# A change to a kernel

A Trainium2 kernel in raw Bass. Each change is traced through the code before it is run; then its result is given, and at the end why.

## The inputs

The reference program's inputs, by name, type and shape:

~~~text
x: float32 [1250, 768]
src: int32 [41250]
dst: int32 [41250]
L0_gnn_W: float32 [768, 768]
L0_gnn_b: float32 [768]
L1_gnn_W1: float32 [768, 1024]
L1_gnn_a_src1: float32 [4, 256]
L1_gnn_a_dst1: float32 [4, 256]
L1_gnn_b1: float32 [1024]
L1_gnn_g1: float32 [1024]
L1_gnn_be1: float32 [1024]
L1_gnn_Wr1: float32 [768, 1024]
L1_gnn_br1: float32 [1024]
L1_gnn_W2: float32 [1024, 768]
L1_gnn_a_src2: float32 [1, 768]
L1_gnn_a_dst2: float32 [1, 768]
L1_gnn_b2: float32 [768]
L1_gnn_g2: float32 [768]
L1_gnn_be2: float32 [768]
L1_gnn_Wr2: float32 [1024, 768]
L1_gnn_br2: float32 [768]
~~~

## The kernel

This version passes the check below. Parts that the changes do not touch are left out, as marked.

~~~python
from contextlib import ExitStack
import concourse.bass as bass
from concourse import mybir
P = 128
N = 1250
T = -(-N // P)
NP = T * P
LAST = N - (T - 1) * P
E = 41250
ET = -(-E // P)
D = 768
KD = D // P
H, HID = 4, 256
HC = H * HID
KH = HC // P
HS = HID + 2
XS = D + 2
WSCALE = 64.0
LN_EPS = 1e-5
SOFTMAX_EPS = 1e-16
SLOPE = 0.2
NEG_BIG = -3e38
WD = 32
NB = NP // WD
SUBS = P // WD
G = 10
GP = G // 2
ETP = -(-ET // G) * G
IOTAS = 8
TAIL = 3
G_SHIFT = 18
G_INVERSE = -(-2 ** G_SHIFT // G)
EG = -(-ET // P)
KS = 2 * NP
PAD_DST = 2000
RANGE_BIG = 1024.0
# ... lines 37 to 39 left out
PSLOTS = 5
ESLOTS = 3
E_BACK = [ESLOTS if k >= ESLOTS else T - max(j for j in range(T) if j % ESLOTS == k) + k for k in range(T)]
E_CREDIT = max(E_BACK)
EVICT_AT = 3
LN_AT, LN_STEP = 5, 7
TR_AFTER, LOW_AFTER = 3, 10
W2_AT = (17, 18, 19, 27, 28, 29, 30, 38)
WR1_AT = {5: (0,), 6: (1, 2), 7: (3,), 8: (4, 5)}
SHIFT_AT = 4
# ... lines 50 to 52 left out
KB = 1024
def gnn_program(nc, x, src, dst, W0, b0, W1, a_src1, a_dst1, b1, g1, be1, Wr1, br1,
                W2, a_src2, a_dst2, b2, g2, be2, Wr2, br2, out):
    dt = mybir.dt
    f32, f16, bf16, i32, i16, u16 = dt.float32, dt.float16, dt.bfloat16, dt.int32, dt.int16, dt.uint16
    ALU, AX, ACT = mybir.AluOpType, mybir.AxisListType, mybir.ActivationFunctionType
    ds = bass.ds
    bytes_of = {f32: 4, i32: 4, f16: 2, bf16: 2, i16: 2, u16: 2}
    with ExitStack() as ctx:
        def sem(name):
            return ctx.enter_context(nc.semaphore(name))
        ARENA = 207 * KB
        arena = ctx.enter_context(nc.sbuf_tensor("arena", [P, ARENA // 4], f32))
        psum = ctx.enter_context(nc.psum_tensor("psum", [P, 8 * 512], f32))
        def at(byte, shape, dtype, parts=P):
            n = 1
            for s in shape:
                n *= s
            size = n * bytes_of[dtype]
            assert byte % 4 == 0 and byte + size <= ARENA, (byte, shape)
            v = arena[0:parts, byte // 4:byte // 4 + -(-size // 4)]
            if dtype != f32:
                v = v.bitcast(dtype)
            v = v[:, 0:n]
            if len(shape) == 2:
                v = v.rearrange("p (a b) -> p a b", a=shape[0])
            elif len(shape) == 3:
                v = v.rearrange("p (a b c) -> p a b c", a=shape[0], b=shape[1])
            return v
        pos = 0
        def small(shape, dtype, parts=P):
            nonlocal pos
            v = at(pos, shape, dtype, parts)
            n = 1
            for s in shape:
                n *= s
            pos += -(-n * bytes_of[dtype] // 4) * 4
            return v
        ident = small([P], f32)
        ident_w = small([P + P - WD], f16)
        ident_h = ident_w[:, P - WD:]
        ones_h = small([2], f16)
        half = small([T], f32)
        flag_i = small([1], i32)
        over = small([1], f32)
        ones_f = small([1], f32)
        deg = small([T], f32)
        deg_hi = small([T], f32)
        dinv = small([T], f32)
        stats = small([2, 6], f32)
        mv = small([2], f32)
        veps = small([1], f32)
        rstd = small([1], f32)
# ... lines 106 to 111 left out
        asd = small([8, T], f32)
# ... lines 113 to 116 left out
        uv = small([8, T], f32)
# ... lines 118 to 126 left out
        assert pos <= 4 * KB, pos
        par_rows = at(4 * KB, [4, HC], f32)
        CT = at(20 * KB, [T, NP], u16)
        assert T * NP * 2 == 25 * KB
        assert 4 * ETP <= 16 * 10 * T and pos >= late_pos + 16 * 10 * T
        zero_h = at(125 * KB, [T * WD], f16)
        lo_s = at(late_pos, [2 * ETP], i16)
        key_s = at(88 * KB, [2 * ETP], i16)
        ring_key = [at(4 * KB + i * G * T * WD * 2, [GP, T * WD, 2], f16) for i in range(2)]
        ring_lo = [at(4 * KB + 2 * G * T * WD * 2, [GP, P, 2], f16), at(204 * KB, [GP, P, 2], f16)]
        lo_io = at(4 * KB + 2 * G * T * WD * 2 + G * P * 2, [P, 2], i16)
        key_io = at(90 * KB, [SUBS, T * WD, 2], i16)
        xt_hi = at(95 * KB, [KD, NP], f16)
# ... lines 140 to 169 left out
        x1t_hi = at(95 * KB, [KD, NP], f16)
        x1t_lo = at(110 * KB, [KD, NP], f16)
# ... lines 172 to 177 left out
        wr1_hi = at(126 * KB, [KD, HC], f16)
        wr1_lo = at(138 * KB, [KD, HC], f16)
        wstr1 = [at(150 * KB, [HC], f32), at(65 * KB + 256, [HC], f32)]
        as_row = [at(156 * KB, [NP], f32), at(161 * KB, [NP], f32)]
        junk = [at(166 * KB + 2560 * i, [NP], bf16) for i in range(2)]
        r_st = [at(172 * KB, [HC], f32), at(176 * KB, [HC], f32)]
# ... lines 184 to 218 left out
        def bank(i, n=512, parts=P):
            return psum[0:parts, 512 * i:512 * i + n]
# ... lines 221 to 226 left out
        p_rows = bank(1, P, 80)
        p_x = [psum[:, 1024 + 1024 * i:2048 + 1024 * i] for i in range(2)]
# ... lines 229 to 231 left out
        x1_d = nc.dram_tensor("x1_scratch", [T, P, D], f32).ap()
        r1_d = nc.dram_tensor("r1_scratch", [T, P, HC], f32).ap()
        r2_d = nc.dram_tensor("r2_scratch", [T, P, D], f32).ap()
        neg_d = nc.dram_tensor("neg_scratch", [P, T * NP], bf16).ap()
        as_d = nc.dram_tensor("as_scratch", [8 * NP], f32).ap()
        uv_d = nc.dram_tensor("uv_scratch", [8 * NP], f32).ap()
        as2_d = nc.dram_tensor("as2_scratch", [2 * NP], f32).ap()
        uv2_d = nc.dram_tensor("uv2_scratch", [2 * NP], f32).ap()
        def everywhere(row):
            return row.rearrange("(a n) -> a n", a=1).to_broadcast([P, row.shape[0]])
        S = {n: sem(n) for n in """
            pads edges iotas ident_ok keys_prep keys_tr tile_rows ranges_f ranges_t ranges_i key_shift
            keys_ready0 keys_ready1 keys_free0 keys_free1 blk_done ct_ok blk_free
            x_in0 x_in1 x_in2 x_in3 x_in4 x_in5 x_in6 x_in7 x_in8 x_in9 x_tr xt_hi_ok xt_lo_ok h_done h_read hs_hi_ok hs_lo_ok
            w_in0 w_in1 w_in2 w_in3 w_in4 w_in5 w_hi w_lo clo_ok deg_done dinv_ok over_ok flag_done flag_ok
            neg_tr neg_ok gcn_done gcn_read gcn_var gcn_rstd x1_ok x1_out
            x1_tr x1t_hi_ok x1t_lo_ok as_ok as_tr as_rows as_dram asr0 asr1 max_ok
            xl_done xl_read xl_ones r1_done r1_read r1_sb r1_out0 r1_out1 neg_out
            uv_free uv_ok uv_tr uv_rows uv_dram uvr0 uvr1 ex_ok g_ok pf_ok p_free rsum_ok att_read
            ln_var ln_rstd h1_ok h1_tr h1t_hi_ok h1t_lo_ok r_in0 r_in1
            as2_ok as2_tr as2_rows as2_dram asr2 neg_in
            xl2_done xl2_hi_ok xl2_lo_ok xl2_ones r2_done r2_sb r2_out0 r2_out1 xb_in0 xb_in1
            uv2_ok uv2_tr uv2_rows uv2_dram uvr2 ex2_ok g2_ok pf2_ok ph2_ok pl2_ok p2_free att2_read last_done
            ln2_var ln2_rstd r2_in0 r2_in1 r2_used out_ok out_dma
# ... lines 256 to 261 left out
            def steps_done(new=0):
                nonlocal here
                here += new
                return here + before
            def enter_loop(i, steps):
                nonlocal before
                outside = (here, before)
                before = before + i * steps
                return outside
            def leave_loop(outside, rounds, steps):
                nonlocal here, before
                assert here - outside[0] == steps, (here - outside[0], steps)
                here, before = outside[0] + rounds * steps, outside[1]
            return steps_done, enter_loop, leave_loop
        X1_ORDER = [s for i in range(T) for s in [("tr", t) for t in (2 * i, 2 * i + 1) if t < T] + [("xl", i)]]
        W_ROWS = [(W0, KD), (W1, KD), (Wr1, KD), (W2, KH), (Wr2, KH)]
        W_FIRST = [sum(k for _, k in W_ROWS[:i]) for i in range(5)]
        W_STAGE = [wst0, wst1, wstr1, wst2, wstr2]
        W_PARTS = [[[hi[:, k, :] for k in range(kn)], [lo[:, k, :] for k in range(kn)]]
# ... lines 281 to 283 left out
        def _(sp):
            full = ET - 1
            sp.wait_ge(S["pads"], 2)
            for a, b in ((src, src_i), (dst, dst_i)):
                sp.dma_start(b[:, 0:2, :], a[0:2 * P * P].rearrange("(g p e) -> p g e", g=2, p=P)).then_inc(S["edges"], 16)
                sp.dma_start(b[0:full - 2 * P, 2, :], a[2 * P * P:full * P].rearrange("(p e) -> p e", e=P)).then_inc(S["edges"], 16)
                sp.dma_start(b[full - 2 * P:full - 2 * P + 1, 2, 0:E - full * P],
                             a[full * P:E].rearrange("(p e) -> p e", p=1)).then_inc(S["edges"], 16)
            def weights(i, ks=None):
                for k in ks if ks is not None else range(W_ROWS[i][1]):
                    q = W_FIRST[i] + k
                    slots = len(W_STAGE[i])
                    before = q - (slots if k >= slots else 6)
                    if before >= 0:
                        sp.wait_ge(S["w_hi"], before + 1)
                        sp.wait_ge(S["w_lo"], before + 1)
                    sp.dma_start(W_STAGE[i][k % slots], W_ROWS[i][0][k * P:(k + 1) * P, :]).then_inc(S[f"w_in{q % 6}"], 16)
# ... lines 301 to 310 left out
            for t in range(T):
                sp.wait_ge(S["x1_ok"], t + 1)
                sp.dma_start(x1_d[t], x1_sb[:, t, :]).then_inc(S["x1_out"], 16)
            sp.wait_ge(S["neg_ok"], T)
            sp.dma_start(neg_d, neg.rearrange("p t n -> p (t n)")).then_inc(S["neg_out"], 16)
            sp.wait_ge(S["x1_out"], 16 * T)
            sp.wait_ge(S["x1_tr"], T)
            weights(2)
            def rows(c, h):
                sp.wait_ge(S["uv_free"], c * H + h + 1)
                for part in range(2):
                    sp.dma_start(uv_row[h % 2][part],
                                 everywhere(uv_d[(part * H + h) * NP + c * W1C:(part * H + h) * NP + (c + 1) * W1C])).then_inc(S[f"uvr{h % 2}"], 16)
            for t in range(T):
                if t == T - 1:
                    sp.wait_ge(S["uv_rows"], 1)
                    sp.dma_start(uv_d.rearrange("(r p) -> r p", p=P), rows_sb).then_inc(S["uv_dram"], 16)
                    sp.wait_ge(S["uv_dram"], 16)
                    rows(0, 0)
                    rows(0, 1)
                sp.wait_ge(S["r1_sb"], t + 1)
                sp.dma_start(r1_d[t], r_st[t % 2]).then_inc(S[f"r1_out{t % 2}"], 16)
            sp.wait_ge(S["r1_out0"], 16 * (T // 2))
            sp.wait_ge(S["r1_out1"], 16 * (T // 2))
            sp.wait_ge(S["uv_ok"], 1)
            def residual(t):
                if t >= 2:
                    sp.wait_ge(S["h1_ok"], t - 1)
                sp.dma_start(r_ld[t % 2], r1_d[t]).then_inc(S[f"r_in{t % 2}"], 16)
# ... lines 340 to 358 left out
            weights(4)
            sp.wait_ge(S["neg_out"], 16)
            sp.wait_ge(S["xl2_done"], T)
            sp.dma_start(neg2_a.rearrange("p t n -> p (t n)"), neg_d[:, 0:(T - 2) * NP]).then_inc(S["neg_in"], 16)
# ... lines 363 to 389 left out
        def _(pool):
# ... lines 391 to 396 left out
            for c in range(2):
                pool.iota(thr[:, c:c + 1], [[0, 1]], base=c * WD, channel_multiplier=WD,
                          allow_small_or_imprecise_dtypes=True).then_inc(S["iotas"], 1)
            pool.iota(t_io, [[1, EG * P]], base=0, **loose).then_inc(S["iotas"], 1)
            pool.memset(ident, 0.0).then_inc(S["ident_ok"], 1)
            pool.memset(ident_w, 0.0).then_inc(S["ident_ok"], 1)
            pool.wait_ge(S["ident_ok"], 2)
            for m, shift in ((ident, 0), (ident_w, P - WD)):
                pool.affine_select(out=m, in_=m, compare_op=ALU.not_equal, fill=1.0, base=shift,
                                   pattern=[[-1, P + shift]], channel_multiplier=1).then_inc(S["ident_ok"], 1)
            pool.memset(x_sb[:, T - 1, :], 0.0).then_inc(S["pads"], 1)
            pool.memset(zero_h, 0.0).then_inc(S["iotas"], 1)
            pool.memset(ones_h, 1.0).then_inc(S["iotas"], 1)
            pool.memset(ones_f, 1.0).then_inc(S["iotas"], 1)
            pool.memset(half, -0.5).then_inc(S["half_ok"], 1)
            def param(name, row, slot, n=HC):
                pool.dma_start(par_rows[:, slot, 0:n], everywhere(row)).then_inc(S[name], 16)
            flat = "h c -> (h c)"
            pool.wait_ge(S["blk_done"], NB)
            param("par_b0", b0, 2, D)
            param("par_br1", br1, 3)
# ... lines 418 to 421 left out
            pool.tensor_tensor(dinv, deg, half, ALU.pow).then_inc(S["dinv_ok"], 1)
            pool.sem_inc(S["gcn_rstd"], 1)
            with pool.Fori(0, T) as t:
                pool.wait_ge(S["gcn_var"], t + 1)
                pool.wait_ge(S["gcn_rstd"], t + 1)
                pool.tensor_tensor(rstd, veps, half[:, 0:1], ALU.pow).then_inc(S["gcn_rstd"], 1)
            pool.wait_ge(S["x1_ok"], T)
            param("par_b1", b1, 2)
            pool.wait_ge(S["neg_tr"], T)
            pool.wait_ge(S["w_lo"], W_FIRST[2])
            for pair in xl_pairs:
                pool.memset(pair[:, :, :, HID:HID + 2], 1.0).then_inc(S["xl_ones"], 1)
            pool.wait_ge(S["as_rows"], 1)
            pool.dma_start(as_d.rearrange("(r p) -> r p", p=P), rows_sb).then_inc(S["as_dram"], 16)
            pool.wait_ge(S["as_dram"], 16)
            for h in range(2):
                pool.dma_start(as_row[h % 2], everywhere(as_d[h * NP:(h + 1) * NP])).then_inc(S[f"asr{h % 2}"], 16)
            pool.wait_ge(S["par_br1"], 16)
            for t in range(T):
                pool.wait_ge(S["r1_read"], t + 3)
                pool.tensor_tensor(r_st[t % 2], r_st[t % 2], par_rows[:, 3, :], ALU.add).then_inc(S["r1_sb"], 1)
                if t == 3:
                    for h in (2, 3):
                        pool.wait_ge(S["max_ok"], 1)
                        pool.dma_start(as_row[h % 2], everywhere(as_d[h * NP:(h + 1) * NP])).then_inc(S[f"asr{h % 2}"], 16)
            param("par_g1", g1, 1)
            param("par_be1", be1, 0)
            pool.wait_ge(S["r1_sb"], T)
            param("par_a2s", a_src2.rearrange(flat), 3, D)
            param("par_a2d", a_dst2.rearrange(flat), 2, D)
            pool.sem_inc(S["ln_rstd"], 1)
            for t in range(T):
                pool.wait_ge(S["ln_var"], t + 1)
                pool.wait_ge(S["ln_rstd"], t + 1)
# ... lines 456 to 468 left out
            pool.wait_ge(S["as2_dram"], 16)
            pool.dma_start(as2_row, everywhere(as2_d[0:NP])).then_inc(S["asr2"], 16)
            pool.wait_ge(S["uv2_rows"], 1)
            pool.dma_start(uv2_d.rearrange("(r p) -> r p", p=P), rows_sb[0:2 * T]).then_inc(S["uv2_dram"], 16)
            pool.wait_ge(S["uv2_dram"], 16)
            for part, row in enumerate((u2_row, v2_row)):
                pool.dma_start(row, everywhere(uv2_d[part * NP:(part + 1) * NP])).then_inc(S["uvr2"], 16)
            pool.sem_inc(S["ln2_rstd"], 1)
            def root(n, js):
                pool.wait_ge(S["ln2_var"], n + 1)
                pool.wait_ge(S["ln2_rstd"], n + 1)
                pool.tensor_tensor(rstd2[:, js], veps2[:, js], half[:, js], ALU.pow).then_inc(S["ln2_rstd"], 1)
# ... lines 481 to 487 left out
        def _(pe):
            pe.wait_ge(S["ident_ok"], 4)
            pe.wait_ge(S["keys_prep"], 4)
            for g in range(EG):
# ... lines 492 to 499 left out
            def transposes(t):
                pe.wait_ge(S[f"x_in{t}"], 16)
                if t >= 2:
                    pe.wait_ge(S["h_read"], t - 1)
                else:
                    pe.wait_ge(S["ident_ok"], 4)
                for k in range(KD):
                    last = pe.transpose(p_out[t % 2][:, k * P:(k + 1) * P], x_sb[:, t, k * P:(k + 1) * P], ident)
                last.then_inc(S["x_tr"], 1)
            transposes(0)
            transposes(1)
            pe.wait_ge(S["ranges_f"], 1)
            for c in range(2):
                last = pe.matmul(p_rng[:, c * NB:(c + 1) * NB], span[:, c:c + 1], ident[0:NB, 0:NB], start=True, stop=True)
            last.then_inc(S["ranges_t"], 1)
            def product(o, lhs, rhs, t, kn, width, ks=None):
                for k in ks or range(kn):
                    for n, part in enumerate(lhs):
                        for m, w in enumerate(rhs[:2 - n]):
                            for a in range(0, width, 512):
                                b = min(a + 512, width)
                                ins = pe.matmul(o[:, a:b], part[:, k, ds(t * P, P)], w[:, k, a:b],
                                                start=(k == 0 and n == 0 and m == 0), stop=(k == kn - 1 and n == 1))
                return ins
            def project_nodes(t, ks):
                if 0 in ks:
                    pe.wait_ge(S["w_lo"], KD)
                    pe.wait_ge(S["xt_lo_ok"], t + 1)
                last = product(p_out[t % 2], (xt_hi, xt_lo), (w0_hi, w0_lo), t, KD, D, ks)
                if KD - 1 in ks:
                    last.then_inc(S["h_done"], 1)
            rounds = pe.alloc_register("pe_rounds")
            counts = [pe.alloc_register(f"pe_groups{i}") for i in range(2)]
            def count_block(b):
# ... lines 534 to 547 left out
                pe.matmul(p_c[slot][:, t * WD:(t + 1) * WD], ident_w[0:WD, P - WD - row:2 * P - WD - row], ident_h[0:WD, 0:WD],
                          start=False, stop=True).then_inc(S["blk_done"], 1)
            def degrees(t):
                for n, made in ((0, "blk_free"), (1, "clo_ok")):
                    pe.wait_ge(S[made], t + 1 if n else (t + 1) * SUBS)
                    for k in range(T):
                        c = c_lo[:, t, k, :] if n else c_hi[:, k, t * P:(t + 1) * P]
                        last = pe.matmul(p_deg[:, n * T + t:n * T + t + 1], c, ones_h[:, 0:1], start=(k == 0), stop=(k == T - 1))
                last.then_inc(S["deg_done"], 1)
# ... lines 557 to 579 left out
            with pe.Fori(0, T // 2) as i:
                for par in range(2):
                    t = i * 2 + par
                    pe.wait_ge(S["gcn_read"], t + 1)
                    def aggregate(counts, k, low=False):
                        for n, part in enumerate((hs_hi, hs_lo)):
                            for a, b in ((0, 512), (512, D)):
                                ins = pe.matmul(p_out[par][:, a:b], counts, part[:, k, a:b],
                                                start=(not low and k == 0 and n == 0),
                                                stop=(not low and k == T - 1 and n == 1))
                        return ins
                    for k in range(T - 1):
                        pe.wait_ge(S["hs_lo_ok"], k + 1)
                        aggregate(c_hi[:, k, ds(t * P, P)], k)
                    pe.wait_ge(S["hs_lo_ok"], T)
                    with pe.If_ne(big, 0):
                        for k in range(T):
                            aggregate(c_lo[:, ds(t, 1), k, :].rearrange("p a n -> p (a n)"), k, True)
                    aggregate(c_hi[:, T - 1, ds(t * P, P)], T - 1).then_inc(S["gcn_done"], 1)
            def masks():
                pe.wait_ge(S["gcn_read"], T + 2)
                for t in range(T):
                    if t >= 2:
                        pe.wait_ge(S["neg_ok"], t - 1)
                    for k in range(T):
                        last = pe.transpose(p_neg[t % 2][:, k * P:(k + 1) * P], c_hi[:, k, t * P:(t + 1) * P], ident_h)
                    last.then_inc(S["neg_tr"], 1)
                pe.wait_ge(S["neg_ok"], T)
            pe.wait_ge(S["gcn_read"], T + 1)
            pe.sem_inc(S["x1t_lo_ok"], 2)
            pe.sem_inc(S["xl_read"], 2)
            for what, t in X1_ORDER:
                if what == "tr":
                    pe.wait_ge(S["x1_ok"], t + 1)
                    pe.wait_ge(S["x1t_lo_ok"], t + 1)
                    for k in range(KD):
                        last = pe.transpose(p_tr[t % 2][:, k * P:(k + 1) * P], x1_sb[:, t, k * P:(k + 1) * P], ident)
                    last.then_inc(S["x1_tr"], 1)
                    if t == 1:
                        masks()
                else:
                    pe.wait_ge(S["w_lo"], W_FIRST[2])
                    pe.wait_ge(S["x1t_lo_ok"], t + 3)
                    pe.wait_ge(S["xl_read"], t + 1)
                    product(p_x[t % 2], (x1t_hi, x1t_lo), (w1_hi, w1_lo), t, KD, HC).then_inc(S["xl_done"], 1)
            pe.wait_ge(S["w_lo"], W_FIRST[3])
            pe.wait_ge(S["xl_read"], T + 2)
            pe.wait_ge(S["as_ok"], 1)
            pe.transpose(p_rows, asd.rearrange("p a t -> p (a t)"), ident).then_inc(S["as_tr"], 1)
            pe.sem_inc(S["r1_read"], 2)
            def r1_tile(t, par):
                pe.wait_ge(S["r1_read"], t + 1)
                product(p_x[par], (x1t_hi, x1t_lo), (wr1_hi, wr1_lo), t, KD, HC).then_inc(S["r1_done"], 1)
            with pe.Fori(0, T // 2 - 1) as i:
                r1_tile(i * 2, 0)
                r1_tile(i * 2 + 1, 1)
            r1_tile(T - 2, 0)
            pe.wait_ge(S["uv_ok"], 1)
            pe.transpose(p_rows, uv.rearrange("p a t -> p (a t)"), ident).then_inc(S["uv_tr"], 1)
            r1_tile(T - 1, 1)
            pe.wait_ge(S["uv_rows"], 1)
            pe.wait_ge(S["r1_read"], T + 2)
            pe.wait_ge(S["xl_ones"], 2)
            def product2(o, t, rhs):
                for k in range(KH):
                    for n, part in enumerate((h1t_hi[t], h1t_lo[t])):
                        for m, w in enumerate(rhs[:2 - n]):
                            for a, b in ((0, 512), (512, D)):
                                ins = pe.matmul(o[:, a:b], part[:, k, :], w[k][:, a:b],
                                                start=(k == 0 and n == 0 and m == 0), stop=(k == KH - 1 and n == 1))
                return ins
            def xl2_tile(t):
                pe.wait_ge(S["h1t_lo_ok"], t + 1)
                if t >= 2:
                    pe.wait_ge(S["xl2_lo_ok"], t - 1)
                product2(p_x[t % 2], t, W_PARTS[3]).then_inc(S["xl2_done"], 1)
            def h1_transposes(t):
                pe.wait_ge(S["h1_ok"], t + 1)
                if t:
                    pe.wait_ge(S["h1t_lo_ok"], t)
                for k in range(KH):
                    last = pe.transpose(p_h[:, k * P:(k + 1) * P], att[t][:, k * P:(k + 1) * P], ident)
                last.then_inc(S["h1_tr"], 1)
            def attend1(n):
                ch, k = n // T, n % T
                pe.wait_ge(S["pf_ok"], n + 1)
                for j in range(C1):
                    if k == 0 and ch:
                        pe.wait_ge(S["att_read"], (ch - 1) * C1 + j + 1)
                    last = pe.matmul(p_att[:, j, 0:HID + 1], pf[n % PSLOTS][:, j * P:(j + 1) * P],
                                     xl[ch % H][:, k, 0:HID + 1], start=(k == 0), stop=(k == T - 1))
                last.then_inc(S["p_free"], 1)
            for n in range(H * T):
                attend1(n)
            for n in range(H * T):
                attend1(H * T + n)
# ... lines 676 to 685 left out
            pe.wait_ge(S["as2_ok"], 1)
            pe.transpose(p_rows[0:2 * T], asd2, ident).then_inc(S["as2_tr"], 1)
            pe.sem_inc(S["r2_sb"], 2)
            for first, end in ((0, SHIFT_AT), (SHIFT_AT, T)):
                if first:
                    pe.wait_ge(S["uv2_ok"], 1)
                    pe.transpose(p_rows[0:2 * T], uv2, ident).then_inc(S["uv2_tr"], 1)
                for t in range(first, end):
                    pe.wait_ge(S["r2_sb"], t + 1)
                    product2(p_x[t % 2], t, W_PARTS[4]).then_inc(S["r2_done"], 1)
            pe.wait_ge(S["uv2_rows"], 1)
            pe.wait_ge(S["r2_sb"], T + 2)
            pe.wait_ge(S["xl2_ones"], 1)
            pe.sem_inc(S["att2_read"], 2)
            def attend(c, k, j):
                for m, (p, xl2, w) in enumerate(((pp_hi, xl2_hi, D + 1), (pp_hi, xl2_lo, D), (pp_lo, xl2_hi, D + 1))):
                    for a, b in ((0, 512), (512, w)):
                        ins = pe.matmul(psum[:, ds((c % 2) * 2048 + j * 1024 + a, b - a)],
                                        p[k % P2SLOTS][:, j * P:(j + 1) * P], xl2[:, k, a:b],
                                        start=(k == 0 and m == 0), stop=(k == T - 1 and m == 2))
                return ins
# ... lines 707 to 721 left out
        def _(act):
            awaited = act.alloc_register("awaited")
            def cast(out_, in_, signal, scale=1.0):
                act.activation(out_, in_, ACT.Copy, scale=scale).then_inc(signal, 1)
            def weights(i, ks=None):
                for k in ks if ks is not None else range(W_ROWS[i][1]):
                    q = W_FIRST[i] + k
                    act.wait_ge(S[f"w_in{q % 6}"], 16 * (q // 6 + 1))
                    cast(W_PARTS[i][0][k], W_STAGE[i][k % len(W_STAGE[i])], S["w_hi"], WSCALE)
            def xt_high(t):
                act.wait_ge(S["x_tr"], t + 1)
                cast(xt_hi[:, :, t * P:(t + 1) * P], p_out[t % 2].rearrange("p (k n) -> p k n", k=KD), S["xt_hi_ok"])
# ... lines 734 to 748 left out
            for t in range(T):
                act.activation(hs_hi[:, t, :], h_sb[:, t, :], ACT.Copy, scale=dinv[:, t:t + 1]).then_inc(S["hs_hi_ok"], 1)
            act.wait_ge(S["hs_lo_ok"], T)
            weights(1)
            for what, t in X1_ORDER:
                if what == "tr":
                    act.wait_ge(S["x1_tr"], t + 1)
                    cast(x1t_hi[:, :, t * P:(t + 1) * P], p_tr[t % 2].rearrange("p (k n) -> p k n", k=KD), S["x1t_hi_ok"])
                else:
                    weights(2, WR1_AT.get(t, ()))
            act.sem_inc(S["uv_free"], 2)
            for t in range(T):
                act.wait_ge(S["r1_done"], t + 1)
                act.wait_ge(S["xl_done"], T)
                if t >= 2:
                    act.wait_ge(S[f"r1_out{t % 2}"], 16 * (t // 2))
                cast(r_st[t % 2], p_x[t % 2], S["r1_read"], 1 / WSCALE)
            act.wait_ge(S["r1_done"], T)
            act.wait_ge(S["uv_ok"], 1)
            act.wait_ge(S["neg_out"], 16)
            def xl2_high(t):
                act.wait_ge(S["xl2_done"], t + 1)
                cast(xl2_hi[:, t, 0:D], p_x[t % 2][:, 0:D], S["xl2_hi_ok"], 1 / WSCALE)
            def h1_high(t):
                act.wait_ge(S["h1_tr"], t + 1)
                cast(h1t_hi[t], p_h.rearrange("p (k n) -> p k n", k=KH), S["h1t_hi_ok"])
            def evict(ch):
                act.wait_ge(S["rsum_ok"], ch + 1)
                for j in range(C1):
                    act.activation(att[ch // H * C1 + j][:, ch % H * HID:(ch % H + 1) * HID], p_att[:, j, 0:HID], ACT.Copy,
                                   scale=rsum[:, j:j + 1]).then_inc(S["att_read"], 1)
            def exps(n):
                ch, k, s = n // T, n % T, n % ESLOTS
                if k == EVICT_AT and ch:
                    evict(ch - 1)
                if k == 0:
                    act.wait_ge(S[f"uvr{ch % 2}"], (ch // 2 + 1) * 32)
                if n >= ESLOTS:
                    act.wait_ge(S["pf_ok"], n - ESLOTS + 1)
                for e, row, a in ((e1, uv_row[ch % 2][0], asd), (e2, uv_row[ch % 2][1], as_s)):
                    act.activation(e[s], row, ACT.Exp, bias=a[:, ch % H, k:k + 1]).then_inc(S["ex_ok"], 1)
            for n in range(H * T):
                exps(n)
            for n in range(H * T):
                if n in W2_AT:
                    k = W2_AT.index(n)
                    act.wait_ge(S["p_free"], (H + 1 + (k > 2) + (k == KH - 1)) * T)
                    weights(3, [k])
# ... lines 797 to 813 left out
                def high2(k):
                    act.reg_mov(awaited, c * T + k + 1 + E_CREDIT)
                    act.wait_ge(S["iotas"], IOTAS)
                    act.wait_ge(S["pf2_ok"], awaited)
                    act.reg_mov(awaited, c * T + k + 1)
                    act.wait_ge(S["iotas"], IOTAS)
                    act.wait_ge(S["p2_free"], awaited)
                    cast(pp_hi[k % P2SLOTS], ppf[k % ESLOTS], S["ph2_ok"])
# ... lines 822 to 831 left out
        def _(dve):
            steps_done, enter_loop, leave_loop = step_count()
            awaited = dve.alloc_register("awaited")
            def weights(i, ks=None):
                for k in ks if ks is not None else range(W_ROWS[i][1]):
                    q = W_FIRST[i] + k
                    dve.wait_ge(S[f"w_in{q % 6}"], 16 * (q // 6 + 1))
                    dve.wait_ge(S["w_hi"], q + 1)
                    dve.scalar_tensor_tensor(W_PARTS[i][1][k], W_STAGE[i][k % len(W_STAGE[i])], WSCALE, W_PARTS[i][0][k],
                                             ALU.mult, ALU.subtract).then_inc(S["w_lo"], 1)
# ... lines 842 to 903 left out
            def xt_low(t):
                dve.wait_ge(S["xt_hi_ok"], t + 1)
                cols = slice(t * P, (t + 1) * P)
                dve.tensor_tensor(xt_lo[:, :, cols], p_out[t % 2].rearrange("p (k n) -> p k n", k=KD), xt_hi[:, :, cols],
                                  ALU.subtract).then_inc(S["xt_lo_ok"], 1)
# ... lines 909 to 925 left out
                    def pairs(v, width):
                        return v[:, ds(g, G)].rearrange("p (a c) -> p a c", c=2).unsqueeze(2).to_broadcast([P, GP, width, 2])
# ... lines 928 to 932 left out
            def low_counts(t):
                dve.wait_ge(S["blk_free"], (t + 1) * SUBS)
                cols = slice(t * P, (t + 1) * P)
                dve.tensor_tensor(c_lo[:, t], CT[:, :, cols], c_hi[:, :, cols], ALU.subtract).then_inc(S["clo_ok"], 1)
# ... lines 937 to 967 left out
            def moments(y, width, signal):
                for m in range(2):
                    ins = dve.bn_stats(stats[:, m, :], y[:, m * width // 2:(m + 1) * width // 2])
                ins.then_inc(S["dve"], 1)
                dve.wait_ge(S["dve"], steps_done(1))
                dve.bn_aggr(mv, stats.rearrange("p a b -> p (a b)")).then_inc(S["dve"], 1)
                dve.wait_ge(S["dve"], steps_done(1))
                dve.tensor_scalar(veps, mv[:, 1:2], LN_EPS, None, ALU.add).then_inc(signal, 1)
            dve.wait_ge(S["par_b0"], 16)
            for t in range(T):
                xt, y = x_sb[:, t, :], y0[:, t % 2, :]
                dve.wait_ge(S["gcn_done"], t + 1)
                dve.scalar_tensor_tensor(y, p_out[t % 2], dinv[:, t:t + 1], xt, ALU.mult, ALU.add).then_inc(S["gcn_read"], 1)
                dve.wait_ge(S["gcn_read"], t + 3)
                dve.tensor_tensor(y, y, par_rows[:, 2, 0:D], ALU.add).then_inc(S["dve"], 1)
                dve.wait_ge(S["dve"], steps_done(1))
                moments(y, D, S["gcn_var"])
# ... lines 985 to 989 left out
            def masks():
                for t in range(T):
                    dve.wait_ge(S["neg_tr"], t + 1)
                    dve.tensor_scalar(neg[:, t, :], p_neg[t % 2], 0.0, NEG_BIG, ALU.is_equal, ALU.mult).then_inc(S["neg_ok"], 1)
            def max_as(row, col, t, out_, mask):
                dve.wait_ge(S["dve"], steps_done() - 1)
                dve.tensor_tensor_reduce(out=out_, in0=mask, in1=row, scale=1.0, scalar=NEG_BIG,
                                         op0=ALU.add, op1=ALU.max, accum_out=mx[:, col, t:t + 1]).then_inc(S["dve"], 1)
                steps_done(1)
            def project(t, heads, width, psum_, junk_, rows=(0, 1)):
                if t:
                    dve.wait_ge(S["dve"], steps_done())
                for j in range(2 * heads):
                    a = slice(j % heads * width, (j % heads + 1) * width)
                    ins = dve.tensor_tensor_reduce(out=junk_[:, j, :], in0=psum_[:, a], in1=par_rows[:, rows[j // heads], a], scale=1.0,
                                                   scalar=0.0, op0=ALU.mult, op1=ALU.add, accum_out=asd_w[:, j, t:t + 1])
                ins.then_inc(S["dve"], 1)
                steps_done(1)
            dve.wait_ge(S["par_a1s"], 16)
            dve.wait_ge(S["par_a1d"], 16)
            for what, t in X1_ORDER:
                if what == "tr":
                    dve.wait_ge(S["x1t_hi_ok"], t + 1)
                    dve.tensor_tensor(x1t_lo[:, :, t * P:(t + 1) * P], p_tr[t % 2].rearrange("p (k n) -> p k n", k=KD),
                                      x1t_hi[:, :, t * P:(t + 1) * P], ALU.subtract).then_inc(S["x1t_lo_ok"], 1)
                    if t == 1:
                        masks()
                else:
                    dve.wait_ge(S["xl_done"], t + 1)
                    project(t, H, HID, p_x[t % 2], a_junk)
                    if t == 0:
                        dve.wait_ge(S["par_b1"], 16)
                    for i, pair in enumerate(xl_pairs):
                        cols = slice(2 * i * HID, 2 * (i + 1) * HID)
                        ins = dve.scalar_tensor_tensor(pair[:, :, t, 0:HID], p_x[t % 2][:, cols].rearrange("p (h n) -> p h n", h=2), 1 / WSCALE,
                                                       par_rows[:, 2, cols].rearrange("p (h n) -> p h n", h=2), ALU.mult, ALU.add)
                    ins.then_inc(S["xl_read"], 1)
                    weights(2, WR1_AT.get(t, ()))
            dve.wait_ge(S["dve"], steps_done())
            dve.tensor_scalar(asd, asd_w, 1 / WSCALE, None, ALU.mult).then_inc(S["as_ok"], 1)
            dve.wait_ge(S["as_ok"], 1)
            dve.tensor_scalar(as_s, asd[:, 0:H, :], SLOPE, None, ALU.mult).then_inc(S["dve"], 1)
            dve.wait_ge(S["dve"], steps_done(1))
            dve.wait_ge(S["as_tr"], 1)
            dve.tensor_copy(rows_sb, p_rows).then_inc(S["as_rows"], 1)
            dve.wait_ge(S["xl_done"], T)
            for t in range(T):
                second = t // (T // 2)
                for h in range(2):
                    if t % (T // 2) == 0:
                        dve.wait_ge(S[f"asr{h}"], 16 * (1 + second))
                    for i in range(2):
                        max_as(as_row[h], 2 * second + h, t % (T // 2) * 2 + i, junk[i], neg[:, t % (T // 2) * 2 + i, :])
                if t == T // 2 - 1:
                    dve.wait_ge(S["dve"], steps_done())
                    dve.sem_inc(S["max_ok"], 1)
            dve.wait_ge(S["dve"], steps_done())
            def shifts(heads, signal):
                ad, z, m = asd[:, heads:2 * heads, :], zz[:, 0:heads, :], mm[:, 0:heads, :]
                dve.tensor_tensor(z, mx[:, 0:heads, :], ad, ALU.add).then_inc(S["dve"], 1)
                dve.wait_ge(S["dve"], steps_done(1))
                dve.scalar_tensor_tensor(m, z, SLOPE, z, ALU.mult, ALU.max).then_inc(S["dve"], 1)
                dve.wait_ge(S["dve"], steps_done(1))
                dve.tensor_tensor(uv[:, 0:heads, :], ad, m, ALU.subtract).then_inc(S["dve"], 1)
                dve.wait_ge(S["dve"], steps_done(1))
                dve.scalar_tensor_tensor(uv[:, heads:2 * heads, :], ad, SLOPE, m, ALU.mult, ALU.subtract).then_inc(signal, 1)
# ... lines 1056 to 1059 left out
            def xl2_low(t):
                dve.wait_ge(S["xl2_hi_ok"], t + 1)
                if t == 0:
                    dve.wait_ge(S["par_a2s"], 16)
                    dve.wait_ge(S["par_a2d"], 16)
                project(t, 1, D, p_x[t % 2], a2_junk, rows=(3, 2))
                dve.scalar_tensor_tensor(xl2_lo[:, t, 0:D], p_x[t % 2][:, 0:D], 1 / WSCALE, xl2_hi[:, t, 0:D],
                                         ALU.mult, ALU.subtract).then_inc(S["xl2_lo_ok"], 1)
            def sums(ch):
                dve.wait_ge(S["p_free"], (ch + 1) * T)
                dve.tensor_scalar(ssum, p_att[:, :, HID:HID + 1].rearrange("p j n -> p (j n)"), SOFTMAX_EPS, None, ALU.add).then_inc(S["dve"], 1)
                dve.wait_ge(S["dve"], steps_done(1))
                if ch:
                    dve.wait_ge(S["att_read"], ch * C1)
                dve.reciprocal(rsum, ssum).then_inc(S["rsum_ok"], 1)
# ... lines 1075 to 1088 left out
            def norm_start(t):
                y = att[t]
                dve.wait_ge(S["att_read"], (t // C1 * H + H - 1) * C1 + t % C1 + 1)
                moments(y, HC, S["ln_var"])
                dve.scalar_tensor_tensor(y, y, mv[:, 0:1], par_rows[:, 1, :], ALU.subtract, ALU.mult).then_inc(S["dve"], 1)
                steps_done(1)
            def norm_end(t):
                y = att[t]
                dve.wait_ge(S["ln_rstd"], t + 2)
                dve.wait_ge(S["dve"], steps_done())
                dve.scalar_tensor_tensor(y, y, rstd, par_rows[:, 0, :], ALU.mult, ALU.add).then_inc(S["dve"], 1)
                dve.wait_ge(S["dve"], steps_done(1))
                dve.wait_ge(S[f"r_in{t % 2}"], (t // 2 + 1) * 16)
                dve.scalar_tensor_tensor(y, y, 0.0, r_ld[t % 2], ALU.max, ALU.add).then_inc(S["h1_ok"], 1)
            def h1_low(t):
                dve.wait_ge(S["h1t_hi_ok"], t + 1)
                dve.tensor_tensor(h1t_lo[t], p_h.rearrange("p (k n) -> p k n", k=KH), h1t_hi[t], ALU.subtract).then_inc(S["h1t_lo_ok"], 1)
# ... lines 1106 to 1168 left out
                def low2(k):
                    dve.wait_ge(S["ph2_ok"], c * T + k + 1)
                    dve.tensor_tensor(pp_lo[k % P2SLOTS], ppf[k % ESLOTS], pp_hi[k % P2SLOTS], ALU.subtract).then_inc(S["pl2_ok"], 1)
# ... lines 1172 to 1234 left out
_INS = ["x", "src", "dst", "L0_gnn_W", "L0_gnn_b", "L1_gnn_W1", "L1_gnn_a_src1", "L1_gnn_a_dst1", "L1_gnn_b1",
        "L1_gnn_g1", "L1_gnn_be1", "L1_gnn_Wr1", "L1_gnn_br1", "L1_gnn_W2", "L1_gnn_a_src2", "L1_gnn_a_dst2",
        "L1_gnn_b2", "L1_gnn_g2", "L1_gnn_be2", "L1_gnn_Wr2", "L1_gnn_br2"]
def kernel(**inputs):
# ... lines 1239 to 1244 left out
    for name in _INS:
        a = _np.ascontiguousarray(inputs[name])
        arrays[f"in_{name}_dram"] = a
        args.append(nc.dram_tensor(f"in_{name}_dram", a.shape, _mybir.dt.from_np(a.dtype), kind="ExternalInput").ap())
    out = nc.dram_tensor("out_dram", (N, D), _mybir.dt.float32, kind="ExternalOutput").ap()
# ... lines 1250 to 1253 left out
~~~

## The check

Each version is built for the chip and then run in the instruction-level simulator with its race detector on. The run must end, and the outputs must be finite and agree with the reference within bounds. A version can fail by a data race, a semaphore race, a deadlock, NaN or inf, wrong values, a read of memory that it has not written, or a refusal by the build. The simulator fills memory that was never written with NaN and refuses most reads of bytes that still belong to an earlier tile. The race detector takes semaphore waits and drains, with what follows from them, as order. Queue order serves between TensorE's matmuls and transposes, except in the row-tile case below; on another engine it does not order a compute instruction's write after an earlier compute instruction's read, whatever the distance. It also counts as data races, when nothing orders them, two engines on one PSUM bank and 32-partition quadrant, reads included; two matmuls from different row tiles of one tiling mode into one bank and quadrant; and two Pool instructions in which different Q7 cores both read or both write the same 16 partitions, the cores being counted from each operand's start partition. A wait on an engine's compute instruction covers its earlier compute instructions. Most reads of SBUF or PSUM bytes last written under another tensor's name are refused, padding included.

## Change 1, to the kernel above

~~~diff
--- before.py
+++ after.py
@@ -96,6 +96,7 @@
         flag_i = small([1], i32)
         over = small([1], f32)
         ones_f = small([1], f32)
+        not_first = small([1], f32)
         deg = small([T], f32)
         deg_hi = small([T], f32)
         dinv = small([T], f32)
@@ -130,6 +131,9 @@
         assert T * NP * 2 == 25 * KB
         assert 4 * ETP <= 16 * 10 * T and pos >= late_pos + 16 * 10 * T
         zero_h = at(125 * KB, [T * WD], f16)
+        ones_row = at(125 * KB + 768, [P], f16, 2)
+        br1_parts = at(184 * KB, [HC], f16, 2)
+        br1_less = at(180 * KB, [HC], f32, 2)
         lo_s = at(late_pos, [2 * ETP], i16)
         key_s = at(88 * KB, [2 * ETP], i16)
         ring_key = [at(4 * KB + i * G * T * WD * 2, [GP, T * WD, 2], f16) for i in range(2)]
@@ -246,7 +250,7 @@
             w_in0 w_in1 w_in2 w_in3 w_in4 w_in5 w_hi w_lo clo_ok deg_done dinv_ok over_ok flag_done flag_ok
             neg_tr neg_ok gcn_done gcn_read gcn_var gcn_rstd x1_ok x1_out
             x1_tr x1t_hi_ok x1t_lo_ok as_ok as_tr as_rows as_dram asr0 asr1 max_ok
-            xl_done xl_read xl_ones r1_done r1_read r1_sb r1_out0 r1_out1 neg_out
+            xl_done xl_read xl_ones r1_done r1_read br1_ok r1_out0 r1_out1 neg_out
             uv_free uv_ok uv_tr uv_rows uv_dram uvr0 uvr1 ex_ok g_ok pf_ok p_free rsum_ok att_read
             ln_var ln_rstd h1_ok h1_tr h1t_hi_ok h1t_lo_ok r_in0 r_in1
             as2_ok as2_tr as2_rows as2_dram asr2 neg_in
@@ -322,13 +326,13 @@
                     sp.dma_start(uv_row[h % 2][part],
                                  everywhere(uv_d[(part * H + h) * NP + c * W1C:(part * H + h) * NP + (c + 1) * W1C])).then_inc(S[f"uvr{h % 2}"], 16)
             for t in range(T):
-                if t == T - 1:
+                if t == T - 2:
                     sp.wait_ge(S["uv_rows"], 1)
                     sp.dma_start(uv_d.rearrange("(r p) -> r p", p=P), rows_sb).then_inc(S["uv_dram"], 16)
                     sp.wait_ge(S["uv_dram"], 16)
                     rows(0, 0)
                     rows(0, 1)
-                sp.wait_ge(S["r1_sb"], t + 1)
+                sp.wait_ge(S["r1_read"], t + 1)
                 sp.dma_start(r1_d[t], r_st[t % 2]).then_inc(S[f"r1_out{t % 2}"], 16)
             sp.wait_ge(S["r1_out0"], 16 * (T // 2))
             sp.wait_ge(S["r1_out1"], 16 * (T // 2))
@@ -408,6 +412,8 @@
             pool.memset(zero_h, 0.0).then_inc(S["iotas"], 1)
             pool.memset(ones_h, 1.0).then_inc(S["iotas"], 1)
             pool.memset(ones_f, 1.0).then_inc(S["iotas"], 1)
+            pool.memset(ones_row, 1.0).then_inc(S["br1_ok"], 1)
+            pool.tensor_scalar(not_first, ident[:, 0:1], -1.0, None, ALU.add).then_inc(S["br1_ok"], 1)
             pool.memset(half, -0.5).then_inc(S["half_ok"], 1)
             def param(name, row, slot, n=HC):
                 pool.dma_start(par_rows[:, slot, 0:n], everywhere(row)).then_inc(S[name], 16)
@@ -425,6 +431,16 @@
                 pool.wait_ge(S["gcn_var"], t + 1)
                 pool.wait_ge(S["gcn_rstd"], t + 1)
                 pool.tensor_tensor(rstd, veps, half[:, 0:1], ALU.pow).then_inc(S["gcn_rstd"], 1)
+            pool.wait_ge(S["par_br1"], 16)
+            pool.wait_ge(S["br1_ok"], 2)
+            pool.tensor_scalar(par_rows[0:2, 3, :], par_rows[0:2, 3, :], WSCALE, None, ALU.mult).then_inc(S["br1_ok"], 1)
+            pool.wait_ge(S["br1_ok"], 3)
+            pool.wait_ge(S["hs_lo_ok"], T)
+            pool.tensor_copy(br1_parts, par_rows[0:2, 3, :]).then_inc(S["br1_ok"], 1)
+            pool.wait_ge(S["br1_ok"], 4)
+            pool.tensor_scalar(br1_less, br1_parts, not_first[0:2], None, ALU.mult).then_inc(S["br1_ok"], 1)
+            pool.wait_ge(S["br1_ok"], 5)
+            pool.tensor_tensor(br1_parts, br1_less, par_rows[0:2, 3, :], ALU.add).then_inc(S["br1_ok"], 1)
             pool.wait_ge(S["x1_ok"], T)
             param("par_b1", b1, 2)
             pool.wait_ge(S["neg_tr"], T)
@@ -436,17 +452,11 @@
             pool.wait_ge(S["as_dram"], 16)
             for h in range(2):
                 pool.dma_start(as_row[h % 2], everywhere(as_d[h * NP:(h + 1) * NP])).then_inc(S[f"asr{h % 2}"], 16)
-            pool.wait_ge(S["par_br1"], 16)
-            for t in range(T):
-                pool.wait_ge(S["r1_read"], t + 3)
-                pool.tensor_tensor(r_st[t % 2], r_st[t % 2], par_rows[:, 3, :], ALU.add).then_inc(S["r1_sb"], 1)
-                if t == 3:
-                    for h in (2, 3):
-                        pool.wait_ge(S["max_ok"], 1)
-                        pool.dma_start(as_row[h % 2], everywhere(as_d[h * NP:(h + 1) * NP])).then_inc(S[f"asr{h % 2}"], 16)
+            for h in (2, 3):
+                pool.wait_ge(S["max_ok"], 1)
+                pool.dma_start(as_row[h % 2], everywhere(as_d[h * NP:(h + 1) * NP])).then_inc(S[f"asr{h % 2}"], 16)
             param("par_g1", g1, 1)
             param("par_be1", be1, 0)
-            pool.wait_ge(S["r1_sb"], T)
             param("par_a2s", a_src2.rearrange(flat), 3, D)
             param("par_a2d", a_dst2.rearrange(flat), 2, D)
             pool.sem_inc(S["ln_rstd"], 1)
@@ -512,14 +522,14 @@
             for c in range(2):
                 last = pe.matmul(p_rng[:, c * NB:(c + 1) * NB], span[:, c:c + 1], ident[0:NB, 0:NB], start=True, stop=True)
             last.then_inc(S["ranges_t"], 1)
-            def product(o, lhs, rhs, t, kn, width, ks=None):
+            def product(o, lhs, rhs, t, kn, width, ks=None, begun=False):
                 for k in ks or range(kn):
                     for n, part in enumerate(lhs):
                         for m, w in enumerate(rhs[:2 - n]):
                             for a in range(0, width, 512):
                                 b = min(a + 512, width)
                                 ins = pe.matmul(o[:, a:b], part[:, k, ds(t * P, P)], w[:, k, a:b],
-                                                start=(k == 0 and n == 0 and m == 0), stop=(k == kn - 1 and n == 1))
+                                                start=(not begun and k == 0 and n == 0 and m == 0), stop=(k == kn - 1 and n == 1))
                 return ins
             def project_nodes(t, ks):
                 if 0 in ks:
@@ -623,22 +633,24 @@
                     pe.wait_ge(S["xl_read"], t + 1)
                     product(p_x[t % 2], (x1t_hi, x1t_lo), (w1_hi, w1_lo), t, KD, HC).then_inc(S["xl_done"], 1)
             pe.wait_ge(S["w_lo"], W_FIRST[3])
-            pe.wait_ge(S["xl_read"], T + 2)
-            pe.wait_ge(S["as_ok"], 1)
-            pe.transpose(p_rows, asd.rearrange("p a t -> p (a t)"), ident).then_inc(S["as_tr"], 1)
-            pe.sem_inc(S["r1_read"], 2)
-            def r1_tile(t, par):
-                pe.wait_ge(S["r1_read"], t + 1)
-                product(p_x[par], (x1t_hi, x1t_lo), (wr1_hi, wr1_lo), t, KD, HC).then_inc(S["r1_done"], 1)
-            with pe.Fori(0, T // 2 - 1) as i:
-                r1_tile(i * 2, 0)
-                r1_tile(i * 2 + 1, 1)
-            r1_tile(T - 2, 0)
-            pe.wait_ge(S["uv_ok"], 1)
-            pe.transpose(p_rows, uv.rearrange("p a t -> p (a t)"), ident).then_inc(S["uv_tr"], 1)
-            r1_tile(T - 1, 1)
+            pe.wait_ge(S["br1_ok"], 6)
+            for t in range(T):
+                o = p_x[t % 2]
+                if t < 2:
+                    pe.wait_ge(S["xl_read"], T + 1 + t)
+                else:
+                    pe.wait_ge(S["r1_read"], t - 1)
+                if t == T - 1:
+                    pe.wait_ge(S["uv_ok"], 1)
+                    pe.transpose(p_rows, uv.rearrange("p a t -> p (a t)"), ident).then_inc(S["uv_tr"], 1)
+                for a in (0, 512):
+                    pe.matmul(o[:, a:a + 512], ones_row, br1_parts[:, a:a + 512], start=True, stop=False)
+                product(o, (x1t_hi, x1t_lo), (wr1_hi, wr1_lo), t, KD, HC, range(KD // 2), True)
+                if t == 0:
+                    pe.wait_ge(S["as_ok"], 1)
+                    pe.transpose(p_rows, asd.rearrange("p a t -> p (a t)"), ident).then_inc(S["as_tr"], 1)
+                product(o, (x1t_hi, x1t_lo), (wr1_hi, wr1_lo), t, KD, HC, range(KD // 2, KD), True).then_inc(S["r1_done"], 1)
             pe.wait_ge(S["uv_rows"], 1)
-            pe.wait_ge(S["r1_read"], T + 2)
             pe.wait_ge(S["xl_ones"], 2)
             def product2(o, t, rhs):
                 for k in range(KH):
@@ -666,6 +678,8 @@
                 for j in range(C1):
                     if k == 0 and ch:
                         pe.wait_ge(S["att_read"], (ch - 1) * C1 + j + 1)
+                    elif k == 0 and j in (2, 4):
+                        pe.wait_ge(S["r1_read"], T - 2 + j // 2)
                     last = pe.matmul(p_att[:, j, 0:HID + 1], pf[n % PSLOTS][:, j * P:(j + 1) * P],
                                      xl[ch % H][:, k, 0:HID + 1], start=(k == 0), stop=(k == T - 1))
                 last.then_inc(S["p_free"], 1)
@@ -757,15 +771,14 @@
                 else:
                     weights(2, WR1_AT.get(t, ()))
             act.sem_inc(S["uv_free"], 2)
-            for t in range(T):
+            def r1_evict(t):
                 act.wait_ge(S["r1_done"], t + 1)
-                act.wait_ge(S["xl_done"], T)
                 if t >= 2:
                     act.wait_ge(S[f"r1_out{t % 2}"], 16 * (t // 2))
                 cast(r_st[t % 2], p_x[t % 2], S["r1_read"], 1 / WSCALE)
-            act.wait_ge(S["r1_done"], T)
-            act.wait_ge(S["uv_ok"], 1)
-            act.wait_ge(S["neg_out"], 16)
+            act.wait_ge(S["xl_done"], T)
+            for t in range(T - 1):
+                r1_evict(t)
             def xl2_high(t):
                 act.wait_ge(S["xl2_done"], t + 1)
                 cast(xl2_hi[:, t, 0:D], p_x[t % 2][:, 0:D], S["xl2_hi_ok"], 1 / WSCALE)
@@ -787,7 +800,12 @@
                     act.wait_ge(S["pf_ok"], n - ESLOTS + 1)
                 for e, row, a in ((e1, uv_row[ch % 2][0], asd), (e2, uv_row[ch % 2][1], as_s)):
                     act.activation(e[s], row, ACT.Exp, bias=a[:, ch % H, k:k + 1]).then_inc(S["ex_ok"], 1)
-            for n in range(H * T):
+            act.wait_ge(S["uv_ok"], 1)
+            act.wait_ge(S["neg_out"], 16)
+            for n in range(ESLOTS):
+                exps(n)
+            r1_evict(T - 1)
+            for n in range(ESLOTS, H * T):
                 exps(n)
             for n in range(H * T):
                 if n in W2_AT:
@@ -1005,6 +1023,7 @@
                                                    scalar=0.0, op0=ALU.mult, op1=ALU.add, accum_out=asd_w[:, j, t:t + 1])
                 ins.then_inc(S["dve"], 1)
                 steps_done(1)
+            dve.wait_ge(S["br1_ok"], 6)
             dve.wait_ge(S["par_a1s"], 16)
             dve.wait_ge(S["par_a1d"], 16)
             for what, t in X1_ORDER:
~~~

### Trace

1. The diff in order.
   - New SBUF: `not_first` (4 bytes), `ones_row` at 125 KB+768 on 2 partitions, `br1_parts` at 184 KB, `br1_less` at 180 KB.
   - Semaphore `r1_sb` becomes `br1_ok`.
   - SP issues the uv rows at t = T-2 and waits `r1_read` in place of `r1_sb`.
   - Pool builds `ones_row` and `not_first` early, and the split bias after the GCN loop. Its ten bias adds and its `r1_sb` wait go.
   - PE: `product` gets `begun`. The r1 loop is unrolled, with a K=2 bias matmul. The as transpose moves inside tile 0. `attend1` gains `r1_read` waits.
   - ACT: tile 9's eviction moves behind `exps(0..2)`. The `r1_done >= T` wait before the exps goes.
   - DVE waits `br1_ok >= 6` before the X1 loop.

2. Space. T = 10, so `zero_h` is 320 f16 = 640 bytes and ends at 125 KB+640. `ones_row` takes 768..1024, ending at 126 KB where `wr1_hi` begins. `x1t_lo` is 6*1280*2 = 15 KB from 110 KB, ending at 125 KB. `r_st[1]` ends at 180 KB, `br1_less` covers 180..184 KB and `br1_parts` 184..186 KB. None of these printed ranges overlap; several views (lines 140-169, 184-218) are left out.

3. Values. `not_first` is ident column 0 minus 1: 0 on partition 0, -1 on partition 1. Slot 3 becomes 64*b. `br1_parts` is f16(64b), `br1_less` is 0 and -hi, and the last add gives hi on row 0 and 64b-hi on row 1. The ones matmul sums them, and the eviction scales by 1/64. The arithmetic is right.

4. Does accumulation start correctly? The bias matmul has `start=True` on each 512-column bank with M=128. The Trainium skill's PSUM page says such a matmul clears the whole bank over the quadrants it writes; later matmuls with `begun` add. `range(3)` and `range(3, 6)` are both truthy, so `ks or range(kn)` keeps them. The as transpose inside tile 0 writes bank 1, while p_x[0] is banks 2-3. The bias uses K=2 from partition 0 and the product K=128, so they are not two row tiles of one mode.

5. PSUM reuse. `xl_read` is preset to 2. t=0 waits 11 (xl tile 8, p_x[0]) and t=1 waits 12. t=2 waits `r1_read` 1, t=9 waits 8. `attend1` j=2 waits 9 and j=4 waits 10, matching banks 2-3 and bank 4 if p_att steps by banks (its line is left out). Bank 1 is guarded by `uv_rows`.

6. Could the waits form a cycle? SP at t=8 waits `uv_rows`, which needs `uv_tr` on PE at t=9, which needs `r1_read` 8. ACT's tile 7 needs `r1_out1` 48, from tiles 1, 3, 5, all issued before SP's t=8. Tile 8 needs `r1_out0` 64, from tiles 0, 2, 4, 6. `exps(0)` needs `uvr0` 32, which SP issues with `uv_free` 2 already given. Tile 9's eviction needs `r1_out1` 64, tile 7 included. `max_ok` is awaited by Pool and set by DVE after half its loop. DVE's `br1_ok` 6 needs only the GCN stage, already behind it. No cycle.

7. What went with the removed `r1_sb` wait? `par_a2s` overwrites slot 3, last read by the Pool add that makes `br1_ok` 6. DVE waits for 6 before the X1 loop, and Pool waits `as_rows` and `max_ok` from DVE afterwards, so the load is ordered. Slots 0-2 were last read by DVE before `max_ok`. That closes it.

8. Pool's bias chain. Waits 2, 3, 4, 5 separate the scale, copy, multiply and add. The rewrite of `br1_parts` follows the read that gave 5. All operands start at partition 0, so one core does all the work on partitions 0-1. All increments of `br1_ok` come from Pool.

9. The first link is different: `pool.tensor_scalar(not_first, ident[:, 0:1], -1.0, None, ALU.add)` reads `ident`. Who wrote those bytes? First `pool.memset(ident, 0.0)`, then `affine_select(out=m, ...)` signalling `ident_ok` 3. What orders the read after that write? The only Pool wait nearby is `pool.wait_ge(S["ident_ok"], 2)`, standing before the `affine_select` calls and met by the two memsets. Between writer and reader stand the second select and the memsets of `x_sb`, `zero_h`, `ones_h`, `ones_f` and `ones_row`, none of them a wait. PE waits `ident_ok` 4; Pool does not. The later `br1_ok` 2 wait orders uses of `not_first`, not its own input.

10. Does queue order close it? The Trainium skill's GPSIMD page says consecutive Pool instructions are not a barrier between cores, but one core starts N+1 after its share of N. Here both instructions start at partition 0, so core k reads partitions it wrote itself; the silicon hazard described there does not arise. The check, however, takes waits and drains as order and credits queue order to TensorE. The kernel itself waits between `memset(ident)` and `affine_select`, a write then a read on Pool with equal partitions, and likewise DVE waits on `as_ok` for its own `asd`. Six intervening instructions are distance, not a wait. Whether the detector credits distance to a read after a write is not stated. The finding stands as a likely race on `ident`.

11. Exps before tile 9 finishes. ACT formerly reached them after `r1_done` 10; now `exps(0..2)`, and pf 0..2 made from them, can run while PE reads x1t, wr1 and `br1_parts` for tile 9. The addresses of `e1`, `e2`, `pf` are in lines left out, so an overlap cannot be decided.

12. Weighing. Values, banks and progress hold. The one access with no ordering line is the early read of `ident` column 0 by Pool after its own `affine_select`, met at the very start; step 11 adds an undecided risk of the same kind. The forecast is a data race, with a pass remaining possible if queue distance is credited.

Verdict before the run: it fails with a data race (chance of passing: 40 in 100).

### Result

The version failed with a data race.

~~~text
RaceCondition: Single-core race (core 0)
READ(arena) without proper synchronization with prior op WRITE(arena) which is Pool instruction #15, but this READ is only synchronized with Pool instructions through #14.
Prior Instruction I-353 :  PL TensorScalarAffineSelect out=[dt.float32@arena_set:[[52992, 128], [1, 128]]] in=[R[Pool_val_1065353216_354], dt.float32@arena_set:[[52992, 128], [1, 128]]] base=0 pattern=[[-1, 128]] channel_multiplier=1 compare_op=AluOpType.not_equal fill_value=nan  update:S[ident_ok]++1
Current Instruction I-364 :  PL TensorScalarPtr out=[dt.float32@arena_set+254:[[52992, 128], [1, 1]]] in=[dt.float32@arena_set:[[52992, 128], [1, 1]], -1] op0=AluOpType.add reverse0=False op1=AluOpType.bypass reverse1=False apply_transpose=False is_tensor_scalar_addr=False is_scalar_tensor_tensor=False is_tensor_tensor_scan=False negate_second_output=False  update:S[br1_ok]++1
~~~

## Trying a fix

Step 9 of the trace found it: I-364, the `tensor_scalar` into `not_first`, reads `ident`, which I-353, `affine_select`, Pool instruction #15, wrote; Pool is synchronized only through #14. The repair tried here waits on `ident_ok`, after both selects and before that read.

~~~diff
--- before.py
+++ after.py
@@ -414,4 +414,5 @@
             pool.memset(ones_f, 1.0).then_inc(S["iotas"], 1)
             pool.memset(ones_row, 1.0).then_inc(S["br1_ok"], 1)
+            pool.wait_ge(S["ident_ok"], 4)
             pool.tensor_scalar(not_first, ident[:, 0:1], -1.0, None, ALU.add).then_inc(S["br1_ok"], 1)
             pool.memset(half, -0.5).then_inc(S["half_ok"], 1)
~~~

Count 4 needs both memsets and both selects, all earlier on Pool, so the wait orders the read of `ident` and cannot deadlock. No count or address changes. The later bias chain already has its waits. The remaining risk is a fault the early stop hid: `exps(0)` to `exps(2)` now run before tile 9 is evicted, and `e1`, `e2` and `pf` have left-out addresses. The views at 125, 180 and 184 KB share that doubt. A pass is more likely. Chance of passing: 72 in 100.

The patched version failed with a data race.

~~~text
RaceCondition: Single-core race (core 0)
WRITE(arena) without proper synchronization with prior op READ(arena) which is PE instruction #2380, but this WRITE is only synchronized with PE instructions through #2379. The current op is SDMA packets on HWDGE queue of SP (qSPDynamicHW) engines 0,1,2,3,4,5,6,7,8,9,10,11,12,13,14,15 (#55 on engine 0).
Prior Instruction I-3598 :  PE Matmult out=[dt.float32@psum_set+2048:[[4096, 128], [1, 512]]] in=[dt.float16@arena_set+94208:[[105984, 2], [1, 512]], dt.float16@arena_set+64384:[[105984, 2], [1, 128]]] start_tensor_calc=True stop_tensor_calc=False tile_size=(32, 128) tile_position=(0, 0) 
[cut]
~~~

### A second try, on top of the first

The first fault is gone; another that it hid shows. I-3598 reads f16 element 94208, byte 188416 = 184 KB: `br1_parts`, with `ones_row` at 64384. Its output starts at float 2048, column 0 of `p_x[1]`, so it is an odd tile's first bias matmul, #2380. The writer is an SP load; the message is cut before its address. At t = T-2 SP waits `uv_rows` and calls `rows(0, 0)`, likely into 184 KB. `uv_rows` follows `uv_tr`, whose transpose the change puts just before tile 9's bias matmuls: likely #2379. Nothing orders the load after them. Issuing both bias matmuls before that transpose makes `uv_tr` cover the last reads of `br1_parts` and `ones_row`; moving `br1_parts` would guess at left-out addresses.

~~~diff
--- before.py
+++ after.py
@@ -642,9 +642,9 @@
                 else:
                     pe.wait_ge(S["r1_read"], t - 1)
+                for a in (0, 512):
+                    pe.matmul(o[:, a:a + 512], ones_row, br1_parts[:, a:a + 512], start=True, stop=False)
                 if t == T - 1:
                     pe.wait_ge(S["uv_ok"], 1)
                     pe.transpose(p_rows, uv.rearrange("p a t -> p (a t)"), ident).then_inc(S["uv_tr"], 1)
-                for a in (0, 512):
-                    pe.matmul(o[:, a:a + 512], ones_row, br1_parts[:, a:a + 512], start=True, stop=False)
                 product(o, (x1t_hi, x1t_lo), (wr1_hi, wr1_lo), t, KD, HC, range(KD // 2), True)
                 if t == 0:
~~~

With the transpose behind the bias matmuls, `uv_tr`, `uv_rows` and the SP load follow every read of `br1_parts`; `exps(0)`, which waits for `uvr0`, follows too. The bias needs only `r1_read` 8, so no cycle arises. The transpose writes bank 1 and leaves the sums in banks 4 and 5 alone. What remains is that the early exps and their products may write bytes that tile 9's product still reads, at left-out addresses. A pass is likelier. Chance of passing: 77 in 100.

The patched version passed the check.

The run confirms both orders together; no run tested the swap alone, and the patched version was not run on a chip. The swap cures the second fault and gives up only the transpose of `uv` ahead of tile 9's bias matmuls. The first cause's "after both selects" asks too much: `ident_ok` 3 already covers the select of `ident`. That `rows(0, 0)` reaches 184 KB was guessed from left-out lines.

## Why change 1 failed

The check as stated takes waits and drains, with what follows from them, as order; the first message shows that instructions standing between a Pool write and a later Pool read do not replace a wait. Before the change the printed reader of `ident` after the selects was PE, behind its own wait for `ident_ok` 4.

The second rule: a wait on an engine's compute instruction covers its earlier compute instructions and none after it. A load released through a transpose is therefore unordered against matmuls issued behind that transpose, unless another wait orders them. Before the change the uv load was released the same way, but `br1_parts` and its readers did not exist.

On a chip, the select and the read of `ident` both start at partition 0, so each core reads partitions it wrote itself. The GPSIMD page describes stale reads where a different core wrote the bytes. It does not promise that a core's own write has landed by then, so harm is unclear.

The trace in hindsight. The forecast of the verdict was right. Step 9 decided it, and step 10 left open whether distance is credited to a read after a write; the message settles that it is not here.

Step 6 followed the SP loads of the uv rows for progress alone and did not ask which bytes they overwrite while tile 9 still has reads to come. Step 2 left views unseen, and the second fault likely lies there. Step 11 looked for a later overlap in the early exps; the patched version passed with those exps in place, so the check found no race there. Step 12 called the early read of `ident` the one access with no ordering line; that is false, since the second message reports a read of `br1_parts` that nothing orders before an SP load. The first try's forecast named the view at 184 KB as a doubt, but leaned to a pass that did not come.

To carry over. When an added Pool instruction reads a buffer that an earlier Pool compute instruction wrote, look for a wait or a drain that covers the writer: a Pool wait on its own increment or on that of a later Pool compute instruction, or one from which that order follows. Count whether the value waited for includes it; instructions in between do not replace the wait in this check. When a new buffer shares an arena, also list the loads released by each signal, and check that its last reader is ordered before the load: a compute instruction issued on the same engine before the compute instruction that gives the signal, or covered by another wait or drain.
